# A change to a kernel

A Trainium2 kernel in raw Bass. Each change is traced through the code before it is run; then its result is given, and at the end why.

## The inputs

From the reference program:

~~~python
kernel_name = 'mk_flamingo_gated_d4_seqx_r4_766c80'
~~~

The reference program's inputs, by name, type and shape:

~~~text
x: float32 [4, 512, 512]
ctx_1024: float32 [4, 512, 256]
fside_BxSx2_0: float32 [4, 512, 2]
g_xattn: float32 [4]
g_ffn: float32 [4]
L0_xattn_Wq: float32 [512, 512]
L0_xattn_bq: float32 [512]
L0_xattn_Wk: float32 [256, 512]
L0_xattn_bk: float32 [512]
L0_xattn_Wv: float32 [256, 512]
L0_xattn_bv: float32 [512]
L0_xattn_Wkv_dca: float32 [256, 1024]
L0_xattn_bkv_dca: float32 [1024]
L0_xattn_qn_w: float32 [32]
L0_xattn_qn_b: float32 [32]
L0_xattn_kn_w: float32 [32]
L0_xattn_kn_b: float32 [32]
L0_xattn_kn_dca_w: float32 [32]
L0_xattn_kn_dca_b: float32 [32]
L0_xattn_Wo: float32 [512, 512]
L0_xattn_bo: float32 [512]
L0_ffn_up_weight: float32 [2048, 512]
L0_ffn_down_weight: float32 [512, 2048]
L0_ffn_up_scale: float32 [2048]
L0_ffn_down_scale: float32 [512]
L0_ffn_output_scale: float32 [1]
L1_xattn_Wq: float32 [128, 256]
L1_xattn_bq: float32 [128]
L1_xattn_Wk: float32 [128, 256]
L1_xattn_bk: float32 [128]
L1_ffn_weight: int8 [512, 512]
L1_ffn_w_scale: float32 [512, 1]
L1_ffn_bias: float32 [512]
L2_xattn_in_proj_w: float32 [512, 256]
L2_xattn_conv_w: float32 [512, 4]
L2_xattn_conv_b: float32 [512]
L2_xattn_x_proj_w: float32 [48, 512]
L2_xattn_dt_proj_w: float32 [512, 16]
L2_xattn_dt_proj_b: float32 [512]
L2_xattn_A_log: float32 [512, 16]
L2_xattn_D: float32 [512]
L2_ffn_gate_w: float32 [8, 512]
L2_ffn_w_gate: float32 [8, 512, 352]
L2_ffn_w_up: float32 [8, 512, 352]
L2_ffn_w_down: float32 [8, 352, 512]
L3_xattn_Wq: float32 [512, 512]
L3_xattn_Wkv: float32 [256, 1024]
L3_xattn_Wout: float32 [512, 512]
L3_xattn_bout: float32 [512]
L3_ffn_Wsh_up: float32 [2, 512, 256]
L3_ffn_Wsh_down: float32 [2, 256, 512]
L3_ffn_Wrt_up: float32 [16, 512, 256]
L3_ffn_Wrt_down: float32 [16, 256, 512]
L3_ffn_W_router: float32 [512, 16]
~~~

## The kernel

This version passes the check below. Parts that the changes do not touch are left out, as marked.

~~~python
from contextlib import ExitStack
import numpy as np
import concourse.bass as bass
from concourse import mybir
F32 = mybir.dt.float32
F16 = mybir.dt.float16
I8 = mybir.dt.int8
I32 = mybir.dt.int32
U32 = mybir.dt.uint32
ACT = mybir.ActivationFunctionType
ALU = mybir.AluOpType
AX = mybir.AxisListType
P = 128
B, S, D, C = 4, 512, 512, 256
T = B * S
NT = T // P
# ... lines 17 to 24 left out
    def __init__(self, engine, sem, base=0):
        self.engine, self.sem, self.base, self.n = engine, sem, base, 0
    def link(self, instruction):
        self.n += 1
        instruction.then_inc(self.sem, 1)
        self.engine.wait_ge(self.sem, self.base + self.n)
class Env:
    def __init__(self, nc, stack, ins):
        self.nc, self.ins, self.stack, self.names = nc, ins, stack, 0
        self.sems, self.live = [], ExitStack()
    def sem(self, name):
        self.names += 1
        handle = self.live.enter_context(self.nc.semaphore(f"{name}_{self.names}"))
        self.sems.append(handle)
        return handle
    def dma_sem(self, name):
        self.names += 1
        return self.stack.enter_context(self.nc.semaphore(f"{name}_{self.names}"))
# ... lines 43 to 52 left out
            def _(pool):
                for r in runs:
                    pool.sem_clear(r)
        self.live.close()
        self.sems, self.live = [], ExitStack()
    def keep(self, name, shape, dt):
        return self.stack.enter_context(self.nc.sbuf_tensor(name, shape, dt))
def tiles_of(nc, ctx, tag):
    def sb(name, shape, dt=F32):
        return ctx.enter_context(nc.sbuf_tensor(f"{tag}_{name}", shape, dt))
    def ps(name, shape, dt=F32):
        return ctx.enter_context(nc.psum_tensor(f"{tag}_{name}", shape, dt))
    return sb, ps
def at(tile, t):
    return tile[:, bass.ds(t, 1), :].rearrange("p a d -> p (a d)")
def row_of(ap, n):
    return ap.rearrange("(a n) -> a n", a=1).to_broadcast([P, n])
def setup_block(nc, env):
    env.x = env.keep("x_res", [P, NT, D], F32)
    env.ctx_hi = env.keep("ctx_hi", [P, KC, T], F16)
    env.ctx_lo = env.keep("ctx_lo", [P, KC, T], F16)
    env.th = env.keep("tanh_gates", [P, 8], F32)
    env.id32 = env.keep("ident32", [P, P], F32)
    env.id16 = env.keep("ident16", [P, P], F16)
    env.stats = env.keep("x_stats", [P, NT, 6], F32)
    env.eps5, env.eps6 = env.keep("eps5", [P, 1], F32), env.keep("eps6", [P, 1], F32)
    ins = env.ins
    with ExitStack() as ctx:
        sb, _ = tiles_of(nc, ctx, "su")
        ctx32 = sb("ctx32", [P, KC, T])
        graw = sb("graw", [P, 8])
        x_in, ctx_in, g_in = env.sem("x_in"), env.sem("ctx_in"), env.sem("gates_in")
        cleared, hi_done, done = env.sem("ident_cleared"), env.sem("ctx_hi_done"), env.sem("setup_done")
        block = ctx.enter_context(nc.Block())
        @block.sync
        def _(sp):
            sp.dma_start(ctx32[:], ins["ctx_t"].rearrange("(k p) t -> p k t", p=P)).then_inc(ctx_in, 16)
            sp.dma_start(graw[:, 0:4], row_of(ins["g_xattn"], 4)).then_inc(g_in, 16)
            sp.dma_start(graw[:, 4:8], row_of(ins["g_ffn"], 4)).then_inc(g_in, 16)
            sp.dma_start(env.x[:], ins["x"].rearrange("(t p) d -> p t d", p=P)).then_inc(x_in, 16)
            sp.wait_ge(x_in, 16)
        @block.gpsimd
        def _(pool):
            nc.gpsimd.memset(env.eps5[:], 1e-5).then_inc(done, 1)
            nc.gpsimd.memset(env.eps6[:], 1e-6).then_inc(done, 1)
            nc.gpsimd.memset(env.id32[:], 0.0).then_inc(cleared, 1)
            nc.gpsimd.memset(env.id16[:], 0.0).then_inc(cleared, 1)
            pool.wait_ge(cleared, 2)
            for m in (env.id32, env.id16):
                nc.gpsimd.affine_select(out=m[:], in_=m[:], compare_op=ALU.not_equal, fill=1.0, base=0,
                                        pattern=[[-1, P]], channel_multiplier=1).then_inc(done, 1)
        @block.scalar
        def _(act):
            act.wait_ge(g_in, 32)
            nc.scalar.activation(env.th[:], graw[:], ACT.Tanh).then_inc(done, 1)
            act.wait_ge(ctx_in, 16)
            nc.scalar.activation(env.ctx_hi[:], ctx32[:], ACT.Copy, scale=SC).then_inc(hi_done, 1)
        @block.vector
        def _(dve):
            dve.wait_ge(hi_done, 1)
            nc.vector.scalar_tensor_tensor(out=env.ctx_lo[:], in0=ctx32[:], scalar=SC, in1=env.ctx_hi[:],
                                           op0=ALU.mult, op1=ALU.subtract).then_inc(done, 1)
            dve.wait_ge(done, 6)
# ... lines 116 to 121 left out
        last = nc.vector.bn_aggr(out=agg[:, t, :], in_=env.stats[:, t, :])
# ... lines 123 to 125 left out
def norm_block(nc, env, y_hi, y_lo, rows=None, fresh=False):
    NY = 4
    with ExitStack() as ctx:
        env.count += 1
        sb, ps = tiles_of(nc, ctx, f"ln{env.count}")
# ... lines 131 to 137 left out
        block = ctx.enter_context(nc.Block())
        @block.sync
        def _(sp):
            if rows is not None:
                for t in range(NT):
                    sp.wait_ge(y_ready, t + 1)
                    sp.dma_start(rows[t * P:(t + 1) * P, :], y[:, t % NY, :]).then_inc(row_out[t % NY], 16)
                for i in range(NY):
                    sp.wait_ge(row_out[i], 16 * NT // NY)
# ... lines 147 to 185 left out
        def _(act):
            act.wait_ge(var_ready, 1)
            root(nc, rstd[:], agg[:, :, 1], env.eps5, P).then_inc(root_done, 1)
            for t in range(0, NT, 2):
                for u in range(2):
                    act.wait_ge(t_ready, t + u + 1)
# ... lines 192 to 200 stand in the diff
        sb, ps = tiles_of(nc, ctx, f"rt{env.count}")
        sem = env.sem
# ... lines 203 to 207 left out
        hot, hot2, tops = sb("hot", [P, NT, n_exp]), sb("hot2", [P, NT, n_exp]), sb("tops", [P, NT, 2])
        cs = sb("cs", [P, 1])
        both, tri, ones = sb("both", [P, NT, n_exp], F16), sb("tri", [P, P], F16), sb("ones", [P, P], F16)
# ... lines 211 to 225 stand in the diff
        shifted, exped, own = env.sem("logits_shifted"), env.sem("logits_exp"), env.sem("router_dve")
        block = ctx.enter_context(nc.Block())
# ... lines 228 to 230 left out
        def _(sp):
            sp.dma_start(w32[:], w_router.rearrange("(k p) e -> p k e", p=P)).then_inc(w_in, 16)
        @block.gpsimd
        def _(pool):
            nc.gpsimd.iota(rampi[:], pattern=[[1, n_exp]], base=0, channel_multiplier=0).then_inc(ramp_done, 1)
# ... lines 236 to 241 stand in the diff
            nc.gpsimd.affine_select(out=tri[:], in_=tri[:], compare_op=ALU.is_ge, fill=0.0, base=-1,
                                    pattern=[[1, P]], channel_multiplier=-1).then_inc(tri_done, 1)
        @block.scalar
        def _(act):
            act.wait_ge(w_in, 16)
            nc.scalar.activation(w_hi[:], w32[:], ACT.Copy, scale=SW).then_inc(hi_done, 1)
            act.wait_ge(shifted, 1)
            nc.scalar.activation(prob[:], logit[:], ACT.Exp).then_inc(exped, 1)
        @block.tensor
        def _(pe):
# ... lines 252 to 261 left out
            pe.wait_ge(hot_ready, 1)
            for out, m in ((p_rank, tri), (p_total, ones)):
# ... lines 264 to 278 stand in the diff
            dve.wait_ge(logit_done, 1)
            c.link(nc.vector.tensor_scalar(logit[:], pl[:], 1.0 / (SY * SW), None, ALU.mult))
            c.link(nc.vector.tensor_reduce(red[:], logit[:], AX.X, ALU.max))
            nc.vector.tensor_tensor(logit[:], logit[:], over_e(red[:]), ALU.subtract).then_inc(shifted, 1)
# ... lines 283 to 293 left out
            if renorm:
                c.link(nc.vector.tensor_tensor(red[:], top[:, :, 0], top[:, :, 1], ALU.add))
                c.link(nc.vector.reciprocal(inv[:], red[:]))
                for j in range(2):
                    last = nc.vector.tensor_tensor(tops[:, :, j], top[:, :, j], inv[:], ALU.mult)
# ... lines 299 to 311 stand in the diff
                c.link(nc.vector.tensor_tensor(before[:, t, :], before[:, t - 1, :], p_total[:, t - 1, :], ALU.add))
            c.link(nc.vector.tensor_tensor(need[:], before[:, NT - 1, :], p_total[:, NT - 1, :], ALU.add))
# ... lines 314 to 320 left out
            c.link(nc.vector.scalar_tensor_tensor(out=where[:], in0=base[:, 0:n_exp].unsqueeze(1).to_broadcast(
                [P, NT, n_exp]), scalar=float(SLOTS), in1=where[:], op0=ALU.mult, op1=ALU.add))
# ... lines 323 to 331 stand in the diff
            c.link(nc.vector.scalar_tensor_tensor(out=slotf[:], in0=tile[:], scalar=-float(P), in1=slotf[:],
                                                  op0=ALU.mult, op1=ALU.add))
            def spread(v, n):
                return v.rearrange("p t j -> p (t j)").unsqueeze(2).to_broadcast([P, 2 * NT, n])
            c.link(nc.vector.tensor_tensor(hot_p[:], ramp_pf[:].unsqueeze(1).to_broadcast([P, 2 * NT, P]),
# ... lines 337 to 345 stand in the diff
                                                      op0=ALU.is_ge, op1=ALU.add))
# ... lines 347 to 353 stand in the diff
    chunks = [min(P, inner - i) for i in range(0, inner, P)]
    NC = len(chunks)
# ... lines 356 to 358 left out
    TB = T // 512
    with ExitStack() as ctx:
        env.count += 1
        sb, ps = tiles_of(nc, ctx, f"ex{env.count}")
# ... lines 363 to 375 left out
        po = [ps(f"po{i}", [P, D]) for i in range(TPB)]
# ... lines 377 to 380 left out
        dn_done, acc_done, own = env.sem("down_done"), env.sem("acc_done"), env.sem("expert_dve")
        block = ctx.enter_context(nc.Block())
# ... lines 383 to 419 left out
        def _(pool):
            nc.gpsimd.memset(acc[:], 0.0).then_inc(acc0, 1)
# ... lines 422 to 524 left out
        def _(dve):
# ... lines 526 to 556 left out
            def add(e, tb, final):
                for j in range(TPB):
                    t = tb * TPB + j
                    r = (e * SPE + tb) * TPB + j
                    dve.wait_ge(dn_done, r + 1)
# ... lines 562 to 572 left out
            def expert(e, w, ahead):
                final = not ahead
# ... lines 575 to 584 left out
            if n_exp > 2:
                with dve.Fori(0, n_exp // EPI - 1) as i:
                    e = i * EPI
                    expert(e, 0, True)
# ... lines 589 to 596 stand in the diff
    chunks = [min(P, inner - i) for i in range(0, inner, P)]
    NC, full, rest = len(chunks), inner // P, inner % P
    n_dn = 2 if rest else 1
    smid = {"silu": 64.0, "gelu": 256.0}[kind]
# ... lines 601 to 607 stand in the diff
        up32, dn32 = sb("up32", [P, 2, n_up, KD, inner]), sb("dn32", [P, 2, NC, D])
        up16 = [sb(f"up16{h}", [P, 2, n_up, KD, inner], F16) for h in "hl"]
        dn16 = [sb(f"dn16{h}", [P, 2, NC, D], F16) for h in "hl"]
        cur, g = sb("cur", [P, 2, HS], I32), sb("g", [P, 2, HS, D])
        y16 = [sb(f"y16{h}", [P, 2, KD, SLOTS], F16) for h in "hl"]
        mid = sb("mid", [P, 2, SLOTS])
# ... lines 614 to 642 stand in the diff
        def down_pieces(t, w):
            return [t[:, w, 0:full, :]] + ([t[0:rest, w, full, :]] if rest else [])
        @block.sync
        def _(sp):
            def load(s, w, reuse):
                if reuse:
                    sp.wait_ge(up_ready, n_up * (s - 1))
                    sp.sem_inc(load_go, 1)
                    sp.wait_ge(dn_ready, n_dn * (s - 1))
                    sp.sem_inc(load_go, 1)
# ... lines 653 to 659 left out
                if rest:
                    sp.dma_start(dn32[0:rest, w, full, :],
                                 w_down[bass.ds(e, 1), full * P:inner, :].rearrange("e p n -> p (e n)")
                                 ).then_inc(dn_in[w], 16)
# ... lines 664 to 685 stand in the diff
                if reuse:
                    pool.wait_ge(g_T, s - 1)
                    pool.sem_inc(g_go, 1)
                nc.gpsimd.tensor_copy(cur[:, w, :], step_token[:, bass.ds(s * HS, HS)]).then_inc(cur_done, 1)
                pool.wait_ge(cur_done, s + 1)
                pool.sem_inc(g_go, 1)
# ... lines 692 to 721 stand in the diff
                pe.wait_ge(g_in[w], 16 * turns(s, w))
                if reuse:
# ... lines 724 to 745 left out
            def down(s, w, first):
                pe.wait_ge(dn_ready, n_dn * (s + 1))
                pe.wait_ge(lo_done, NC * (s + 1))
                for h in range(HS):
                    if not first:
                        pe.wait_ge(o_done, HS * (s - 1) + h + 1)
# ... lines 752 to 758 left out
                    last.then_inc(dn_done, 1)
            def step(s, w, first, early, last):
                if not last:
                    transposes(s + 1, 1 - w, True)
                up(s, w, first)
                if not first:
# ... lines 765 to 771 stand in the diff
                act.wait_ge(g_T, s + 1)
                if reuse:
# ... lines 774 to 776 left out
            def up_high(s, w, j, reuse):
                act.wait_ge(up_in[w], 8 * n_up * turns(s, w))
                if reuse:
                    act.wait_ge(up_done, NC * (s - 1))
                nc.scalar.activation(up16[0][:, w, j, :, :], up32[:, w, j, :, :], ACT.Copy, scale=SW).then_inc(up_hi, 1)
            def down_high(s, w, reuse):
                act.wait_ge(dn_in[w], 8 * n_dn * turns(s, w))
                if reuse:
                    act.wait_ge(dn_done, HS * (s - 1))
                for a, b in zip(down_pieces(dn16[0], w), down_pieces(dn32, w)):
                    nc.scalar.activation(a, b, ACT.Copy, scale=SW).then_inc(dn_hi, 1)
            def chunk(s, w, c, first, early):
# ... lines 789 to 797 left out
                if not early:
# ... lines 799 to 808 stand in the diff
                for c in range(NC):
                    chunk(s, w, c, first, early)
                    if not last and c < n_up:
                        up_high(s + 1, 1 - w, c, not first)
                if not first:
                    results(s - 1, 1 - w)
                if not last:
                    down_high(s + 1, 1 - w, not first)
            y_high(0, 0, False)
            for j in range(n_up):
# ... lines 819 to 825 stand in the diff
                dve.wait_ge(yh_done, s + 1)
                nc.vector.scalar_tensor_tensor(out=y16[1][:, w, :, :], in0=pT[:],
                                               scalar=SY, in1=y16[0][:, w, :, :], op0=ALU.mult, op1=ALU.subtract).then_inc(yl_done, 1)
# ... lines 829 to 833 left out
            def down_low(s, w):
                for i, (a, b, c) in enumerate(zip(*(down_pieces(t, w) for t in (dn16[1], dn32, dn16[0])))):
                    dve.wait_ge(dn_hi, n_dn * s + i + 1)
                    nc.vector.scalar_tensor_tensor(out=a, in0=b, scalar=SW, in1=c, op0=ALU.mult,
                                                   op1=ALU.subtract).then_inc(dn_ready, 1)
# ... lines 839 to 848 left out
            def step(s, w, first, early, last):
                if not last:
                    y_low(s + 1, 1 - w)
                for c in range(NC):
                    chunk(s, w, c)
                    if not last and c < n_up:
                        up_low(s + 1, 1 - w, c)
                if not last:
                    down_low(s + 1, 1 - w)
            y_low(0, 0)
            for j in range(n_up):
# ... lines 860 to 886 stand in the diff
        env.count += 1
        y_hi = ctx.enter_context(nc.sbuf_tensor(f"y_hi{env.count}", [P, KD, T], F16))
        y_lo = ctx.enter_context(nc.sbuf_tensor(f"y_lo{env.count}", [P, KD, T], F16))
        rows = nc.dram_tensor(f"normalised{index}", (T, D), F32, kind="Internal").ap()
# ... lines 891 to 911 stand in the diff
    TAIL = P if rope else P - 16
    ins = env.ins
# ... lines 914 to 916 left out
    with ExitStack() as ctx:
        env.count += 1
        sb, _ = tiles_of(nc, ctx, f"aw{env.count}")
        stage = {key: sb(f"st_{key}", [P, kk, D]) for key, _, kk in jobs}
        mean = sb("mean", [P, KD, D // 16])
        rows = sb("rows", [w["nb"], D])
# ... lines 923 to 925 left out
        sem = env.sem
        w_in = {key: sem(f"w_in_{key}") for key, _, _ in jobs}
        rows_in, small_in, rows_out = sem("bias_rows_in"), sem("small_in"), sem("bias_rows_out")
# ... lines 929 to 936 left out
        block = ctx.enter_context(nc.Block())
# ... lines 938 to 960 left out
        def _(pool):
            ch = Chain(pool, pown)
            g = nc.gpsimd
            if not rope:
                mask = w["mask"]
                ch.link(g.memset(mask[:], 1.0))
                ch.link(g.affine_select(out=mask[:, 0:1], in_=mask[:, 0:1], compare_op=ALU.is_ge, fill=0.0,
                                        base=TAIL - 1, pattern=[[0, 1]], channel_multiplier=-1))
                ch.link(g.affine_select(out=mask[:, 1:2], in_=mask[:, 1:2], compare_op=ALU.is_ge, fill=0.0,
                                        base=-TAIL, pattern=[[0, 1]], channel_multiplier=1))
# ... lines 971 to 986 left out
            if not rope:
                g.affine_select(out=crow[:, 2, :], in_=crow[:, 2, :], compare_op=ALU.is_ge, fill=0.0,
                                base=TAIL - 1, pattern=[[-1, P]], channel_multiplier=0)
                g.affine_select(out=crow[:, 3, :], in_=crow[:, 3, :], compare_op=ALU.is_ge, fill=0.0,
                                base=-TAIL, pattern=[[1, P]], channel_multiplier=0)
# ... lines 992 to 1114 left out
        last = nc.tensor.matmul(out, row, bias, start=(n == 0), stop=(n == total - 1))
# ... lines 1116 to 1128 left out
        sb, ps = tiles_of(nc, ctx, f"ap{env.count}")
# ... lines 1130 to 1140 left out
        slot, before, used = [], [], {}
# ... lines 1142 to 1146 left out
        sem = env.sem
# ... lines 1148 to 1159 left out
        block = ctx.enter_context(nc.Block())
# ... lines 1161 to 1458 left out
        sb, ps = tiles_of(nc, ctx, f"ac{env.count}")
# ... lines 1460 to 1477 left out
        psS, psM, po, px = ps("S", [P, 4, S]), ps("M", [P, 2, S]), ps("o", [P, S]), ps("x", [P, S])
        psT = px[:].rearrange("p (j q) -> p j q", q=P)
        t4 = px[:].rearrange("p (j h c) -> p j h c", h=GH, c=VC)
        sem = env.sem
# ... lines 1482 to 1493 left out
        block = ctx.enter_context(nc.Block())
# ... lines 1495 to 1507 left out
        ring, use = {}, []
# ... lines 1509 to 1557 left out
            def spread(b):
                if b:
                    pool.wait_ge(v_in[0], 16 * b)
                if b >= 2:
                    pool.wait_ge(pv_done, (b - 1) * UB)
                ch.link(g.tensor_copy(V[b % 2][:, :, :, 0:HD], Vc[:].rearrange("p j (h d) -> p j h d", d=HD)))
                g.sem_inc(v_ready, 1)
# ... lines 1565 to 1871 left out
        sb, ps = tiles_of(nc, ctx, f"ao{env.count}")
# ... lines 1873 to 1875 left out
        sem = env.sem
        a_in = [sem(f"a_in{b}") for b in range(B)]
        at_T, ah_done, al_done, wo_done, x_done = sem("attn_T"), sem("attn_hi"), sem("attn_lo"), sem("wo"), sem("x_done")
        block = ctx.enter_context(nc.Block())
        @block.sync
        def _(sp):
            for b in range(B):
                sp.dma_start(A[:, b], w["a_d"][b]).then_inc(a_in[b], 16)
# ... lines 1884 to 1905 left out
        def _(act):
            for t in range(NT):
                act.wait_ge(at_T, t + 1)
                if t >= NA:
                    act.wait_ge(wo_done, t - NA + 1)
                nc.scalar.activation(a16[:, t % NA, 0], pt[t % NA][:], ACT.Copy, scale=SA).then_inc(ah_done, 1)
# ... lines 1912 to 1930 left out
    ins = env.ins
# ... lines 1932 to 1938 left out
            return nc.dram_tensor(f"{name}{index}", shape, dt, kind="Internal").ap()
# ... lines 1940 to 1990 left out
    ins = env.ins
    th = env.th[:, 4:5]
    HS, NE = 256, 8
    NC = HS // P
    TB = NT // TPB
    NS = TB * NE
    SM = 4.0
    env.y1_stack, env.taps_stack = ExitStack(), ExitStack()
    env.y1 = [env.y1_stack.enter_context(nc.sbuf_tensor(f"y1_{h}", [P, KD, T], F16)) for h in "hl"]
    env.taps = [env.taps_stack.enter_context(nc.sbuf_tensor(f"taps_{h}", [P, TAPS, KC, D], F16, side="right"))
                for h in "hl"]
# ... lines 2002 to 2005 left out
        sb, ps = tiles_of(nc, ctx, f"f0{env.count}")
# ... lines 2007 to 2018 left out
        po = [ps(f"o{i}", [P, D]) for i in range(TPB)]
        py, pz = ps("yt", [P, KD, P]), ps("zt", [P, KD, P])
        sem = env.sem
# ... lines 2022 to 2028 left out
        dn_done, acc_done, o_read, x_done = sem("down_done"), sem("acc_done"), sem("out_read"), sem("x_done")
        block = ctx.enter_context(nc.Block())
# ... lines 2031 to 2049 left out
        def _(pool):
            pool.wait_ge(tap_in, 32)
            nc.gpsimd.tensor_scalar(cw[:], cw[:], SW, None, ALU.mult).then_inc(cw_done, 1)
            pool.wait_ge(cw_done, 1)
            for j in range(TAPS):
                if j:
                    pool.wait_ge(tap_lo, j)
                nc.gpsimd.tensor_tensor(tap[:], in32[:], cw[:, j:j + 1, :].to_broadcast([P, KC, D]), ALU.mult
                                        ).then_inc(tap_ready, 1)
                pool.wait_ge(tap_ready, j + 1)
                pool.wait_ge(tap_hi, j + 1)
                nc.gpsimd.tensor_tensor(tap_l[:, j, :, :], tap[:], tap_h[:, j, :, :], ALU.subtract).then_inc(tap_lo, 1)
# ... lines 2062 to 2274 left out
    ins = env.ins
# ... lines 2276 to 2278 left out
        sb, ps = tiles_of(nc, ctx, f"x1{env.count}")
# ... lines 2280 to 2286 left out
        pq, pe_, pt, po = ps("q", [P, 2, S]), ps("e", [P, 2, S]), ps("t", [P, 2, 4, P]), ps("o", [P, 2, S])
        sem = env.sem
# ... lines 2289 to 2291 left out
        t_done, th_done, tl_done, o_done, x_done = sem("att_T"), sem("att_hi"), sem("att_lo"), sem("out"), sem("x_done")
        block = ctx.enter_context(nc.Block())
        LAG = TPB + 2
        @block.sync
        def _(sp):
            for i, n in enumerate(("Wq1", "Wk1")):
                sp.dma_start(w32[:, i, :, :], ins[n].rearrange("(k p) d -> p k d", p=P)).then_inc(w_in, 16)
            for i, n in enumerate(("bq1", "bk1")):
                sp.dma_start(bias[:, i:i + 1], ins[n]).then_inc(w_in, 16)
# ... lines 2301 to 2440 left out
    ins = env.ins
    BIG = 12582912.0
    R, NS = 16, 16
# ... lines 2444 to 2447 left out
    env.ssm = ExitStack()
# ... lines 2449 to 2452 left out
    env.ssm_tiles = (u, delta, du, bc)
    with ExitStack() as ctx:
        env.count += 1
        sb, ps = tiles_of(nc, ctx, f"f1{env.count}")
# ... lines 2457 to 2462 left out
        o32, o16 = sb("o32", [P, 2, D]), sb("o16", [P, 2, D], F16)
# ... lines 2464 to 2468 left out
        po = [ps(f"o{i}", [P, D]) for i in range(2)]
        pu = [ps(f"u{i}", [P, S]) for i in range(2)]
        px, pd = ps("x", [P, S]), ps("d", [P, 2, S])
        sem = env.sem
        w_in, c_in, w_done, own = sem("w_in"), sem("consts_in"), sem("w_done"), sem("f1_dve")
        var_ready, root_done = sem("variances"), sem("roots")
        q_ready, t_done, t_ev, o_done = sem("q_ready"), sem("q_T"), sem("q_T_ev"), sem("out")
        scaled, biased, x_done = sem("scaled"), sem("biased"), sem("x_done")
# ... lines 2477 to 2481 left out
        block = ctx.enter_context(nc.Block())
# ... lines 2483 to 2490 left out
        def _(sp):
            sp.dma_start(cb[:], ins["conv_b_t"]).then_inc(cb_in, 16)
            sp.dma_start(w8.rearrange("p (k n) -> p k n", k=KD), ins["weight1"].rearrange("(k p) n -> p k n", p=P)
                         ).then_inc(w_in, 16)
            sp.dma_start(ws[:], row_of(ins["w_scale1"], D)).then_inc(c_in, 16)
            sp.dma_start(bias[:], row_of(ins["bias1"], D)).then_inc(c_in, 16)
            sp.dma_start(xp[:], ins["x_proj"].rearrange("(k p) r -> p k r", p=P)).then_inc(s_in, 16)
            for tile, n in ((dtw, "dt_w"), (dtb, "dt_b_t"), (dd, "D_t")):
                sp.dma_start(tile[:], ins[n]).then_inc(s_in, 16)
# ... lines 2500 to 2768 left out
def ssm_scan_block(nc, env, u, delta, du, bc):
    NS, R = 16, 16
    W = 2
    NP = KD // W
    NG = B * NP
    NU = NG * NS
    RB, RH, RC = 2, 3, 3
    LAG = 4
    with ExitStack() as ctx:
        env.count += 1
        sb, ps = tiles_of(nc, ctx, f"sc{env.count}")
# ... lines 2780 to 2784 left out
        h, hc, cs = sb("h", [P, RH, W, S]), sb("hc", [P, RC, W, S]), sb("cs", [P, 2, S])
        yt = sb("yt", [P, W, S])
        py = ps("y", [P, W, S])
        pb, pc, dA = ps("b", [P, S]), ps("c", [P, S]), ps("dA", [P, 2, W, S])
        sem = env.sem
# ... lines 2790 to 2793 left out
        y_ev, yg_done, yt_done, x_done = (sem(n) for n in ("y_ev", "y_gated", "y_T", "x_done"))
        block = ctx.enter_context(nc.Block())
# ... lines 2796 to 2802 left out
        def _(sp):
            sp.dma_start(A[:], env.ins["A_log_t"].rearrange("(c p) n -> p c n", p=P)).then_inc(a_in, 16)
# ... lines 2805 to 2878 left out
        def _(act):
# ... lines 2880 to 2883 left out
            def gates(b):
# ... lines 2885 to 2911 left out
        def _(dve):
# ... lines 2913 to 2936 left out
            def update(gp):
# ... lines 2938 to 2944 left out
                last.then_inc(x_done, 1)
# ... lines 2946 to 2963 left out
            update(NG - 1)
# ... lines 2965 to 2983 stand in the diff
            {"xattn0": layer_xattn0, "ffn0": layer_ffn0, "xattn1": layer_xattn1,
# ... lines 2985 to 2991 stand in the diff
    HS = 256
# ... lines 2993 to 3033 left out
    arrays, ins = {}, {}
    for name, a in laid_out(inputs).items():
        arrays[f"in_{name}"] = a
        ins[name] = nc.dram_tensor(f"in_{name}", a.shape, mybir.dt.from_np(a.dtype), kind="ExternalInput").ap()
# ... lines 3038 to 3041 left out
~~~

## The check

Each version is built for the chip and then run in the instruction-level simulator with its race detector on. The run must end, and the outputs must be finite and agree with the reference within bounds. A version can fail by a data race, a semaphore race, a deadlock, NaN or inf, wrong values, a read of memory that it has not written, or a refusal by the build. The simulator fills memory that was never written with NaN and refuses most reads of bytes that still belong to an earlier tile.

## Change 1, to the kernel above

~~~diff
--- before.py
+++ after.py
@@ -192,9 +192,11 @@
                     nc.scalar.activation(y_hi[:, :, (t + u) * P:(t + u + 1) * P], yt[u][:], ACT.Copy,
                                          scale=SY).then_inc(hi_ready, 1)
 SLOTS = 256
+HALVES = SLOTS // P
+GATE_LOW = 2048.0
 ROUND = 12582912.0
 def router_block(nc, env, y_hi, y_lo, w_router, n_exp, coef, routing, th, down_scale, renorm, shared):
-    gates, slot, step_expert, step_token = routing
+    step_expert, step_token, step_row, step_gate = routing
     NS = step_expert.shape[1]
     with ExitStack() as ctx:
         env.count += 1
@@ -211,15 +213,19 @@
         before, where = sb("before", [P, NT, n_exp]), sb("where", [P, NT, n_exp])
         need, base = sb("need", [P, n_exp]), sb("base", [P, n_exp + 1])
         slotf, tile = sb("slotf", [P, NT, 2]), sb("tile", [P, NT, 2])
+        top_h, top_l, rest = sb("top_h", [P, NT, 2], F16), sb("top_l", [P, NT, 2], F16), sb("rest", [P, NT, 2])
+        trash, trashf = sb("trash", [P, NS, HALVES], I32), sb("trashf", [P, 2 * NS])
+        rowf, pad = sb("rowf", [P, 2 * NS]), sb("pad", [P, 2 * NS])
         stepi, stepf, owner = sb("stepi", [P, NS], I32), sb("stepf", [P, NS]), sb("owner", [P, NS])
         token, ramp_p = sb("token", [P, NT], I32), sb("ramp_p", [P, P], I32)
         tokenf, ramp_pf = sb("tokenf", [P, NT]), sb("ramp_pf", [P, P])
         hot_p = sb("hot_p", [P, NT * 2, P], F16)
         hot_h = sb("hot_h", [P, NT * 2, 2 * NS], F16)
+        hot_t, hot_g = sb("hot_t", [P, NT * 2, 2 * NS], F16), sb("hot_g", [P, NT * 2, 2, 2 * NS], F16)
         p_rank, p_total = ps("rank", [P, NT, n_exp]), ps("total", [P, NT, n_exp])
-        p_token = ps("slot_token", [P, 2 * NS])
+        p_token, p_gate = ps("slot_token", [P, 2, 2 * NS]), ps("slot_gate", [P, 2, 2 * NS])
         tri_clear, tri_done, hot_ready, counted = sem("tri_clear"), sem("tri"), sem("one_hots"), sem("counted")
-        placed, inverted = sem("places"), sem("inverted")
+        placed, inverted, gates_placed, gates_inverted = sem("places"), sem("inverted"), sem("gate_places"), sem("gates_inv")
         pl = ps("logits", [P, NT, n_exp])
         w_in, hi_done, w_done = env.sem("router_in"), env.sem("router_hi"), env.sem("router_split")
         ramp_done, logit_done = env.sem("ramp"), env.sem("logits")
@@ -236,6 +242,7 @@
             nc.gpsimd.iota(stepi[:], pattern=[[1, NS]], base=0, channel_multiplier=0).then_inc(ramp_done, 1)
             nc.gpsimd.iota(token[:], pattern=[[P, NT]], base=0, channel_multiplier=1).then_inc(ramp_done, 1)
             nc.gpsimd.iota(ramp_p[:], pattern=[[1, P]], base=0, channel_multiplier=0).then_inc(ramp_done, 1)
+            nc.gpsimd.iota(trash[:], pattern=[[SLOTS, NS], [P, HALVES]], base=2 * T + 2, channel_multiplier=1).then_inc(ramp_done, 1)
             nc.gpsimd.memset(ones[:], 1.0).then_inc(tri_done, 1)
             nc.gpsimd.memset(tri[:], 1.0).then_inc(tri_clear, 1)
             pool.wait_ge(tri_clear, 1)
@@ -264,15 +271,23 @@
                 nc.tensor.matmul(out[:], m[:], both[:], start=True, stop=True).then_inc(counted, 1)
             pe.wait_ge(placed, 1)
             for n in range(2 * NT):
-                last = nc.tensor.matmul(p_token[:], hot_p[:, n, :], hot_h[:, n, :], start=(n == 0), stop=(n == 2 * NT - 1))
+                nc.tensor.matmul(p_token[:, 0, :], hot_p[:, n, :], hot_t[:, n, :], start=(n == 0), stop=(n == 2 * NT - 1))
+            for n in range(1, 2 * NT, 2):
+                last = nc.tensor.matmul(p_token[:, 1, :], hot_p[:, n, :], hot_h[:, n, :], start=(n == 1),
+                                        stop=(n == 2 * NT - 1))
             last.then_inc(inverted, 1)
+            pe.wait_ge(gates_placed, 1)
+            for n in range(2 * NT):
+                last = nc.tensor.matmul(p_gate[:], hot_p[:, n, :], hot_g[:, n, :, :], start=(n == 0),
+                                        stop=(n == 2 * NT - 1))
+            last.then_inc(gates_inverted, 1)
         @block.vector
         def _(dve):
             c = Chain(dve, own)
             dve.wait_ge(hi_done, 1)
             nc.vector.scalar_tensor_tensor(out=w_lo[:], in0=w32[:], scalar=SW, in1=w_hi[:], op0=ALU.mult,
                                            op1=ALU.subtract).then_inc(w_done, 1)
-            dve.wait_ge(ramp_done, 4)
+            dve.wait_ge(ramp_done, 5)
             c.link(nc.vector.tensor_copy(ramp[:], rampi[:]))
             c.link(nc.vector.tensor_scalar(cs[:], th, down_scale, None, ALU.mult))
             c.link(nc.vector.memset(coef[:], 1.0))
@@ -299,13 +314,16 @@
                     c.link(last)
             else:
                 c.link(nc.vector.tensor_copy(tops[:], top[:, :, 0:2]))
-            c.link(nc.vector.tensor_scalar(gates[:], tops[:], cs[:], None, ALU.mult))
             for j, h in enumerate((hot, hot2)):
                 c.link(nc.vector.tensor_tensor(h[:], ramp[:].unsqueeze(1).to_broadcast([P, NT, n_exp]),
                                                over_e(idxf[:, :, j]), ALU.is_equal))
             nc.vector.tensor_tensor(both[:], hot[:], hot2[:], ALU.add).then_inc(hot_ready, 1)
             c.link(nc.vector.tensor_scalar(coef[:], coef[:], cs[:], None, ALU.mult))
             c.link(nc.vector.tensor_copy(stepf[:], stepi[:]))
+            c.link(nc.vector.tensor_copy(top_h[:], tops[:]))
+            c.link(nc.vector.tensor_tensor(rest[:], tops[:], top_h[:], ALU.subtract))
+            c.link(nc.vector.tensor_scalar(top_l[:], rest[:], GATE_LOW, None, ALU.mult))
+            c.link(nc.vector.tensor_copy(trashf[:], trash[:].rearrange("p s h -> p (s h)")))
             dve.wait_ge(counted, 2)
             c.link(nc.vector.memset(before[:, 0, :], 0.0))
             for t in range(1, NT):
@@ -323,9 +341,8 @@
             for j, h in enumerate((hot, hot2)):
                 c.link(nc.vector.tensor_tensor(h[:], h[:], where[:], ALU.mult))
                 c.link(nc.vector.tensor_reduce(slotf[:, :, j], h[:], AX.X, ALU.add))
-            c.link(nc.vector.tensor_copy(slot[:], slotf[:]))
-            for i in (tokenf, token), (ramp_pf, ramp_p):
-                c.link(nc.vector.tensor_copy(i[0][:], i[1][:]))
+            c.link(nc.vector.tensor_scalar(tokenf[:], token[:], 1.0, None, ALU.add))
+            c.link(nc.vector.tensor_copy(ramp_pf[:], ramp_p[:]))
             c.link(nc.vector.tensor_scalar(tile[:], slotf[:], 1.0 / P, -(P - 1) / 2 / P, ALU.mult, ALU.add))
             c.link(nc.vector.tensor_scalar(tile[:], tile[:], ROUND, None, ALU.add))
             c.link(nc.vector.tensor_scalar(tile[:], tile[:], -ROUND, None, ALU.add))
@@ -337,9 +354,12 @@
                                            spread(slotf[:], P), ALU.is_equal))
             c.link(nc.vector.tensor_tensor(hot_h[:], ramp_pf[:, 0:2 * NS].unsqueeze(1).to_broadcast(
                 [P, 2 * NT, 2 * NS]), spread(tile[:], 2 * NS), ALU.is_equal))
-            h4 = hot_h[:].rearrange("p (t j) h -> p t (j h)", j=2)
-            nc.vector.tensor_tensor(h4, h4, tokenf[:].unsqueeze(2).to_broadcast([P, NT, 4 * NS]), ALU.mult
-                                    ).then_inc(placed, 1)
+            nc.vector.tensor_tensor(hot_t[:].rearrange("p (t j) h -> p t (j h)", j=2),
+                                    hot_h[:].rearrange("p (t j) h -> p t (j h)", j=2),
+                                    tokenf[:].unsqueeze(2).to_broadcast([P, NT, 4 * NS]), ALU.mult).then_inc(placed, 1)
+            for i, part in enumerate((top_h, top_l)):
+                last = nc.vector.tensor_tensor(hot_g[:, :, i, :], hot_h[:], spread(part[:], 2 * NS), ALU.mult)
+            last.then_inc(gates_placed, 1)
             c.link(nc.vector.memset(owner[:], 0.0))
             for e in range(1, n_exp + 1):
                 c.link(nc.vector.scalar_tensor_tensor(out=owner[:], in0=stepf[:], scalar=base[:, e:e + 1], in1=owner[:],
@@ -347,7 +367,16 @@
             c.link(nc.vector.tensor_scalar(owner[:], owner[:], float(n_exp - 1), float(shared), ALU.min, ALU.add))
             c.link(nc.vector.tensor_copy(step_expert[:], owner[:]))
             dve.wait_ge(inverted, 1)
-            c.link(nc.vector.tensor_copy(step_token[:], p_token[:]))
+            c.link(nc.vector.tensor_scalar(step_token[:], p_token[:, 0, :], -1.0, 0.0, ALU.add, ALU.max))
+            c.link(nc.vector.scalar_tensor_tensor(out=pad[:], in0=p_token[:, 0, :], scalar=0.0, in1=trashf[:],
+                                                  op0=ALU.is_equal, op1=ALU.mult))
+            c.link(nc.vector.tensor_scalar(rowf[:], p_token[:, 0, :], 2.0, -2.0, ALU.mult, ALU.add))
+            c.link(nc.vector.tensor_tensor(rowf[:], rowf[:], p_token[:, 1, :], ALU.add))
+            c.link(nc.vector.tensor_tensor(step_row[:], rowf[:], pad[:], ALU.add))
+            dve.wait_ge(gates_inverted, 1)
+            c.link(nc.vector.tensor_scalar(pad[:], p_gate[:, 1, :], 1.0 / GATE_LOW, None, ALU.mult))
+            c.link(nc.vector.tensor_tensor(pad[:], pad[:], p_gate[:, 0, :], ALU.add))
+            c.link(nc.vector.tensor_scalar(step_gate[:], pad[:], cs[:], None, ALU.mult))
 def experts_block(nc, env, y_hi, y_lo, w_up, w_down, kind, n_exp, inner, coef):
     gated, binary = kind == "silu", kind == "sign"
     n_up = 2 if gated else 1
@@ -589,8 +618,8 @@
                     expert(e + 1, 1, True)
             expert(n_exp - 2, 0, True)
             expert(n_exp - 1, 1, False)
-def routed_block(nc, env, rows, slots_out, w_up, w_down, kind, inner, routing):
-    gates, slot, step_expert, step_token = routing
+def routed_block(nc, env, rows, pairs, w_up, w_down, kind, inner, routing, final):
+    step_expert, step_token, step_row, step_gate = routing
     NS = step_expert.shape[1]
     gated = kind == "silu"
     n_up = 2 if gated else 1
@@ -601,7 +630,7 @@
     s_up = 1.0 / (SY * SW)
     HS = SLOTS // P
     passes = [(0, 0), (1, 0), (0, 1)]
-    CT = HS
+    NBK = 4
     with ExitStack() as ctx:
         env.count += 1
         sb, ps = tiles_of(nc, ctx, f"mo{env.count}")
@@ -614,29 +643,29 @@
         sil = sb("sil", [P, 2, SLOTS]) if gated else None
         mid16 = [sb(f"mid16{h}", [P, 2, NC, SLOTS], F16) for h in "hl"]
         o32 = sb("o32", [P, 2, HS, D])
-        cur_slot = sb("cur_slot", [P, 2, CT, 2], I32)
-        back = [t[:].rearrange("p w h d -> p (w h) d").rearrange("p (j u) d -> p j u d", j=2) for t in (g, o32)]
+        cur_row, cur_gate = sb("cur_row", [P, 2, HS], I32), sb("cur_gate", [P, 2, HS])
+        back = sb("back", [P, NBK, 2, D])
         pT = ps("yT", [P, KD, SLOTS])
         pu = [ps(f"pu{i}", [P, n_up, SLOTS]) for i in range(2)]
         po = [ps(f"po{i}", [P, D]) for i in range(HS)]
         sem = env.sem
         up_in, dn_in = ([sem(f"{n}{i}") for i in range(2)] for n in ("up_in", "dn_in"))
-        g_in, back_in = ([env.dma_sem(f"{n}{i}") for i in range(2)] for n in ("rows_in", "results_in"))
+        g_in, placed_rows = ([env.dma_sem(f"{n}{i}") for i in range(2)] for n in ("rows_in", "results_out"))
         up_hi, up_ready, dn_hi, dn_ready = sem("up_hi"), sem("up_split"), sem("dn_hi"), sem("dn_split")
         cur_done, g_go, g_T, yh_done, yl_done = sem("cur"), sem("gather_go"), sem("rows_T"), sem("y_hi"), sem("y_lo")
         up_done, sil_done, mid_done, hi_done, lo_done = (sem("up_done"), sem("silu"), sem("mid"), sem("mid_hi"),
                                                          sem("mid_lo"))
-        dn_done, o_done, stored, all_stored = sem("down_done"), sem("out_done"), [sem("out0"), sem("out1")], sem("stored")
-        slot_done, added = sem("slot_cur"), sem("x_added")
-        add_own, load_go = sem("add_dve"), sem("load_go")
+        dn_done, o_done, row_done, gate_done = sem("down_done"), sem("out_done"), sem("row_cur"), sem("gate_cur")
+        back_in, pair_done, x_done, x_out = [sem(f"back_in{i}") for i in range(NBK)], sem("pair"), sem("x_done"), sem("x_out")
+        load_go, act_go = sem("load_go"), sem("act_go")
         block = ctx.enter_context(nc.Block())
         def run_steps(engine, step):
-            for s in range(2):
-                step(s, s, s < 1, s < 2, False)
-            with engine.Fori(1, NS // 2 - 1) as i:
+            for s in range(4):
+                step(s, s % 2, s < 1, s < 2, False)
+            with engine.Fori(2, (NS - 2) // 2) as i:
                 step(i * 2, 0, False, False, False)
                 step(i * 2 + 1, 1, False, False, False)
-            for s in (NS - 2, NS - 1):
+            for s in range((NS - 2) // 2 * 2, NS):
                 step(s, s % 2, False, False, s == NS - 1)
         def turns(s, w):
             return s + (2 - w)
@@ -664,22 +693,24 @@
             def step(s, w, first, early, last):
                 if not (isinstance(s, int) and s + 2 >= NS):
                     load(s + 2, w, True)
-                if not first:
-                    store(s - 1, 1 - w)
-            def store(s, w):
-                sp.wait_ge(o_done, HS * (s + 1))
-                sp.sem_inc(load_go, 1)
-                sp.dma_start(slots_out[bass.ds(s * SLOTS, SLOTS), :].rearrange("(h p) d -> p h d", p=P),
-                             o32[:, w, :, :]).then_inc(stored[w], 16)
-            for w in range(2):
-                sp.sem_inc(stored[w], 16)
             load(0, 0, False)
             load(1, 1, False)
             run_steps(sp, step)
-            store(NS - 1, 1)
-            sp.wait_ge(stored[0], 16 * (NS // 2 + 1))
-            sp.wait_ge(stored[1], 16 * (NS // 2 + 1))
-            sp.sem_inc(all_stored, 1)
+            for w in range(2):
+                sp.wait_ge(placed_rows[w], 16 * HS * ((NS + 1 - w) // 2))
+            def fetch(t):
+                sp.dma_start(back[:, t % NBK, :, :], pairs[2 * t * P:2 * (t + 1) * P, :].rearrange("(p j) d -> p j d", j=2)
+                             ).then_inc(back_in[t % NBK], 16)
+            for t in range(NBK):
+                fetch(t)
+            for t in range(NT):
+                sp.wait_ge(x_done, t + 1)
+                if t + NBK < NT:
+                    fetch(t + NBK)
+                if final:
+                    sp.dma_start(env.out[t * P:(t + 1) * P, :], env.x[:, t, :]).then_inc(x_out, 16)
+            if final:
+                sp.wait_ge(x_out, 16 * NT)
         @block.gpsimd
         def _(pool):
             def gather(s, w, reuse):
@@ -692,30 +723,28 @@
                 for h in range(HS):
                     pool.indirect_dma_start(g[:, w, h, :], None, rows, bass.IndirectOffsetOnAxis(cur[:, w, h:h + 1], 0)
                                             ).then_inc(g_in[w], 16)
+            def place_rows(s, w):
+                if not (isinstance(s, int) and s < 2):
+                    pool.wait_ge(placed_rows[w], 8 * HS * (turns(s, w) - 2))
+                    pool.sem_inc(g_go, 1)
+                nc.gpsimd.tensor_copy(cur_row[:, w, :], step_row[:, bass.ds(s * HS, HS)]).then_inc(row_done, 1)
+                pool.wait_ge(row_done, s + 1)
+                pool.sem_inc(g_go, 1)
+                pool.wait_ge(o_done, HS * (s + 1))
+                pool.sem_inc(g_go, 1)
+                for h in range(HS):
+                    pool.indirect_dma_start(pairs, bass.IndirectOffsetOnAxis(cur_row[:, w, h:h + 1], 0), o32[:, w, h, :], None).then_inc(placed_rows[w], 16)
             def step(s, w, first, early, last):
-                if not last:
-                    gather(s + 1, 1 - w, not first)
+                if not (isinstance(s, int) and s + 2 >= NS):
+                    gather(s + 2, w, True)
+                if not first:
+                    place_rows(s - 1, 1 - w)
             gather(0, 0, False)
+            gather(1, 1, False)
             run_steps(pool, step)
-            pool.wait_ge(all_stored, 1)
-            def fetch(i, v, reuse):
-                if reuse:
-                    pool.wait_ge(added, (2 * i + v - 1) * CT)
-                    pool.sem_inc(g_go, 1)
-                nc.gpsimd.tensor_copy(cur_slot[:, v, :, :], slot[:, bass.ds((2 * i + v) * CT, CT), :]
-                                      ).then_inc(slot_done, 1)
-                pool.wait_ge(slot_done, 2 * i + v + 1)
-                pool.sem_inc(g_go, 1)
-                for u in range(CT):
-                    for j in range(2):
-                        pool.indirect_dma_start(back[v][:, j, u, :], None, slots_out,
-                                                bass.IndirectOffsetOnAxis(cur_slot[:, v, u, j:j + 1], 0)
-                                                ).then_inc(back_in[v], 16)
-            for v in range(2):
-                fetch(0, v, False)
-            with pool.Fori(1, NT // (2 * CT)) as i:
-                for v in range(2):
-                    fetch(i, v, True)
+            place_rows(NS - 1, (NS - 1) % 2)
+            for w in range(2):
+                pool.wait_ge(placed_rows[w], 16 * HS * ((NS + 1 - w) // 2))
         @block.tensor
         def _(pe):
             def transposes(s, w, reuse):
@@ -765,7 +794,7 @@
                     down(s - 1, 1 - w, early)
             transposes(0, 0, False)
             run_steps(pe, step)
-            down(NS - 1, 1, False)
+            down(NS - 1, (NS - 1) % 2, False)
         @block.scalar
         def _(act):
             def y_high(s, w, reuse):
@@ -799,10 +828,15 @@
                     act.wait_ge(dn_done, HS * (s - 1))
                 nc.scalar.activation(mid16[0][0:n, w, c, :], mid[0:n, q, :], ACT.Copy, scale=smid).then_inc(hi_done, 1)
             def results(s, w):
-                act.wait_ge(stored[w], 8 * turns(s, w))
+                if not (isinstance(s, int) and s < 2):
+                    act.wait_ge(placed_rows[w], 8 * HS * (turns(s, w) - 2))
+                    act.sem_inc(act_go, 1)
+                nc.scalar.activation(cur_gate[:, w, :], step_gate[:, bass.ds(s * HS, HS)], ACT.Copy).then_inc(gate_done, 1)
+                act.wait_ge(gate_done, s + 1)
+                act.sem_inc(act_go, 1)
                 for h in range(HS):
                     act.wait_ge(dn_done, HS * s + h + 1)
-                    nc.scalar.activation(o32[:, w, h, :], po[h][:], ACT.Copy).then_inc(o_done, 1)
+                    nc.scalar.activation(o32[:, w, h, :], po[h][:], ACT.Copy, scale=cur_gate[:, w, h:h + 1]).then_inc(o_done, 1)
             def step(s, w, first, early, last):
                 if not last:
                     y_high(s + 1, 1 - w, not first)
@@ -819,7 +853,7 @@
                 up_high(0, 0, j, False)
             down_high(0, 0, False)
             run_steps(act, step)
-            results(NS - 1, 1)
+            results(NS - 1, (NS - 1) % 2)
         @block.vector
         def _(dve):
             def y_low(s, w):
@@ -860,27 +894,15 @@
                 up_low(0, 0, j)
             down_low(0, 0)
             run_steps(dve, step)
-            with dve.Fori(0, NT // (2 * CT)) as i:
-                for v in range(2):
-                    dve.wait_ge(back_in[v], (i + 1) * (16 * 2 * CT))
-                    for n in range(3):
-                        for u in range(CT):
-                            t = (2 * i + v) * CT + u
-                            a, b = back[v][:, 0, u, :], back[v][:, 1, u, :]
-                            if n == 0:
-                                nc.vector.tensor_scalar(a, a, gates[:, bass.ds(t, 1), 0], None, ALU.mult
-                                                        ).then_inc(add_own, 1)
-                                continue
-                            dve.wait_ge(add_own, (2 * i + v) * (2 * CT) + (n - 1) * CT + u + 1)
-                            if n == 1:
-                                nc.vector.scalar_tensor_tensor(out=a, in0=b, scalar=gates[:, bass.ds(t, 1), 1], in1=a,
-                                                               op0=ALU.mult, op1=ALU.add).then_inc(add_own, 1)
-                            else:
-                                nc.vector.tensor_tensor(at(env.x, t), at(env.x, t), a, ALU.add).then_inc(added, 1)
-                    for u in range(CT):
-                        t = (2 * i + v) * CT + u
-                        dve.wait_ge(added, t + 1)
-                        nc.vector.bn_stats(out=at(env.stats, t), in_=at(env.x, t))
+            for t in range(NT):
+                dve.wait_ge(back_in[t % NBK], 16 * (t // NBK + 1))
+                a, b = back[:, t % NBK, 0, :], back[:, t % NBK, 1, :]
+                nc.vector.tensor_tensor(a, a, b, ALU.add).then_inc(pair_done, 1)
+                dve.wait_ge(pair_done, t + 1)
+                nc.vector.tensor_tensor(env.x[:, t, :], env.x[:, t, :], a, ALU.add).then_inc(x_done, 1)
+                if not final:
+                    dve.wait_ge(x_done, t + 1)
+                    nc.vector.bn_stats(out=env.stats[:, t, :], in_=env.x[:, t, :])
 def layer_ffn(nc, env, index):
     ins = env.ins
     with ExitStack() as ctx:
@@ -891,21 +913,22 @@
         norm_block(nc, env, y_hi, y_lo, rows, fresh=index == 2)
         th = env.th[:, 4 + index:5 + index]
         n_exp, shared = (8, 0) if index == 2 else (16, 2)
-        NS = 2 * T // SLOTS + n_exp
+        NS = (2 * T + n_exp * (SLOTS - 1)) // SLOTS
         smid = 64.0 if index == 2 else 256.0
         def keep(name, shape, dt):
             return ctx.enter_context(nc.sbuf_tensor(f"{name}{env.count}", shape, dt))
         coef = keep("coef", [P, NT, max(shared, 1)], F32)
-        routing = (keep("gates", [P, NT, 2], F32), keep("slot", [P, NT, 2], I32), keep("step_expert", [P, NS], I32),
-                   keep("step_token", [P, 2 * NS], I32))
-        slots_out = nc.dram_tensor(f"slot_results{index}", (NS * SLOTS, D), F32, kind="Internal").ap()
+        routing = (keep("step_expert", [P, NS], I32), keep("step_token", [P, 2 * NS], I32), keep("step_row", [P, 2 * NS], I32),
+                   keep("step_gate", [P, 2 * NS], F32))
+        final = index == 3
+        pairs = nc.dram_tensor(f"result_pairs{index}", (2 * T + NS * SLOTS, D), F32, kind="Internal").ap()
         router = ins["gate_w_t"] if index == 2 else ins["W_router"]
         router_block(nc, env, y_hi, y_lo, router, n_exp, coef, routing, th, 1.0 / (smid * SW), index == 2, shared)
         if index == 2:
-            routed_block(nc, env, rows, slots_out, [ins["w_gate"], ins["w_up"]], ins["w_down"], "silu", 352, routing)
+            routed_block(nc, env, rows, pairs, [ins["w_gate"], ins["w_up"]], ins["w_down"], "silu", 352, routing, final)
         else:
             experts_block(nc, env, y_hi, y_lo, [ins["exp_up"]], ins["exp_down"], "gelu", shared, 256, coef)
-            routed_block(nc, env, rows, slots_out, [ins["exp_up"]], ins["exp_down"], "gelu", 256, routing)
+            routed_block(nc, env, rows, pairs, [ins["exp_up"]], ins["exp_down"], "gelu", 256, routing, final)
 def attention_weights_block(nc, env, w, rope):
     H, HD = (32, 16) if rope else (16, 32)
     SQK, SM, SA = 64.0, 256.0, 64.0
@@ -2965,19 +2988,11 @@
 def layer_xattn2(nc, env):
     ssm_scan_block(nc, env, *env.ssm_tiles)
     env.ssm.close()
-def store_block(nc, env, out):
-    with ExitStack() as ctx:
-        stored = env.sem("out_stored")
-        block = ctx.enter_context(nc.Block())
-        @block.sync
-        def _(sp):
-            sp.dma_start(out.rearrange("(t p) d -> p t d", p=P), env.x[:]).then_inc(stored, 16)
-            sp.wait_ge(stored, 16)
 LAYERS = ("xattn0", "ffn0", "xattn1", "ffn1", "xattn2", "ffn2", "xattn3", "ffn3")
 def build_program(nc, ins, out, layers=LAYERS):
     with ExitStack() as stack:
         env = Env(nc, stack, ins)
-        env.count = 0
+        env.count, env.out = 0, out
         nc.disable_value_cache = True
         setup_block(nc, env)
         for name in layers:
@@ -2985,7 +3000,6 @@
              "ffn1": layer_ffn1, "xattn2": layer_xattn2, "ffn2": lambda n, e: layer_ffn(n, e, 2),
              "xattn3": layer_xattn3, "ffn3": lambda n, e: layer_ffn(n, e, 3)}[name](nc, env)
             env.recycle()
-        store_block(nc, env, out)
 def laid_out(v):
     a = {k: np.asarray(x) for k, x in v.items()}
     t = np.ascontiguousarray
~~~

### Trace

1. Hunks in order.
   - Router tiles: `top_h/top_l/rest`, `trash`, `rowf`, `pad`, `hot_t`, `hot_g`. `p_token` becomes [P,2,2NS], `p_gate` is new, and so are two semaphores.
   - Pool: a fifth iota, `trash`.
   - PE: two groups into `p_token`, one into `p_gate`.
   - DVE: gates are split into halves, `tokenf` is token+1, and the tail computes `step_token`, `step_row` and `step_gate`.
   - Routed block: `back` has its own storage, and `cur_row`, `cur_gate`, `placed_rows` and others appear. `run_steps` takes an odd NS too.
   - SP: `store` goes; a fetch loop and output stores arrive. Pool: `place_rows` scatters. ACT: `results` scales by the gate. DVE: the tail adds pairs.
   - `layer_ffn`: new NS and `pairs`. `store_block` goes.

2. NS and the step loop. T=2048. Index 2: (4096+8·255)//256 = 23. Index 3: (4096+16·255)//256 = 31. The sum of ceil(c/256) cannot exceed these, so no routed slot falls outside. Steps for 23: 0..3, then `Fori(2, 10)` gives 4..19, then `range(20, 23)`. For 31: 0..3, `Fori(2, 14)` gives 4..27, then 28..30. Each step runs once with parity s%2, and the closing calls use `(NS - 1) % 2` = 0.

3. Prefetch bounds. SP `load(s + 2, w, True)` and the pool's gather are skipped only for integer s with s+2≥NS. Loop maximum s=19 asks for 21, tail 20 asks for 22, and 21 and 22 skip. gather(s+2) waits `g_T` ≥ s+1, so transposes(s) has consumed `g[:, w]`, and before that it had waited `g_in[w]` for the gather DMAs that read `cur[:, w]`. gather(0) and gather(1) are issued before the loop. Every step's rows are fetched once.

4. Is `trash` read before it is written? Iotas on `ramp_done` are rampi, stepi, token, ramp_p, trash: five, and DVE now waits 5. Values are 4098+256s+128h+p; flattened index 2s+h matches the column number slot//128.

5. fp16 exactness. `hot_t` holds token+1 up to 2048, which fp16 represents exactly. `top_l` is the residue times 2048, undone by `1.0 / GATE_LOW`, so the gate keeps about 22 bits. The one-hot sums have one nonzero term each.

6. Two groups in one bank. `p_token` uses at most 2·62·4 = 496 bytes. Group 0 runs n=0..31 to its end; group 1 then starts at n=1 and stops at n=31, both odd. The Trainium skill (PSUM page) says a first matmul clears only written-bits over the bank and leaves data, so the finished column block 0 survives. `inverted` sits on the last matmul, and matmuls complete in program order.

7. Does `placed` cover `hot_p` and `hot_h`? Both are `c.link`ed, so DVE waited for them before issuing `hot_t`. `hot_g` has two writes and one increment, on the second; they are consecutive on VectorE's strict FIFO. The passing code uses the same form. A later element-wise op of equal size cannot finish ahead of the first through one pipeline.

8. Could DVE reading `p_token` collide with PE writing `p_gate`? Those overlap in time after `inverted`. They are separate `psum_tensor` tiles; if tiles were packed within a bank this would be a conflict. The allocator's rounding is not on the page. `pu` for "gelu" is [P,1,256], 1 KiB each, double buffered, which suggests bank rounding without proving it. This remains a residual doubt, not a fault shown.

9. Row arithmetic. Filled slot: 2(token+1)−2+j = 2·token+j. Empty: 0·2−2+0+4098+slot = 4096+slot, below 4096+256·NS. `step_token` for an empty slot is max(−1,0)=0, a legal gather, and its gate is 0. Each op has at most one PSUM input. `pad` is reused only after the linked `step_row`. All scatter indices are distinct, and all 4096 leading rows receive a write.

10. `placed_rows` counts. `turns(s,w)` is s+2 for even s and s+1 for odd. s=2: 16·(4−2)=32, both DMAs of step 0. s=3: turns 4, again 32. s=22: 16·22=352 = 11 prior even steps·32. Final waits: w=0 gives 32·12, w=1 gives 32·11, matching 12 even and 11 odd steps. Each new pair is issued only after the previous pair on that semaphore has landed, so no early increments can satisfy a wait.

11. `o32` and the small copies. ACT `results(s)` waits for the scatter of s−2 before writing `o32[:, w]`; for s<2 the slot is fresh, and the four-step prologue keeps results(0), (1) integer. `cur_row` has the same pool wait. `cur_gate` is written, then `gate_done` ≥ s+1 precedes its use as a [P,1] scale, whose partition is the slot within half h, the same as `po[h]`. A pointer scale is an allowed ACTIVATE operand.

12. Cycle? Pool step s: gather(s+2) needs transposes(s), run in PE step s−1; place_rows(s−1) needs ACT results(s−1) in step s, which needs PE down(s−1) and the scatter of s−3 issued in pool step s−2. PE step s needs gather(s+1), issued in pool step s−1. Every wait points backward.

13. Do two scatters into `pairs` race? The h=0 and h=1 DMAs are unordered, but their rows are disjoint by step 9. Only a detector that counts the whole declared tensor as written would object; the printed lines do not say how it treats indirect writes.

14. Fetch tail. SP waits both `placed_rows` totals before reading `pairs`. `back_in[t % 4]` reaches 16·(t//4+1); fetch(t+4) follows `x_done` ≥ t+1, after both adds have read the slot. DVE waits `pair_done` before the x add. t=15: slot 3, wait 64. With `final`, SP stores after the same `x_done` wait and ends at 256. The removed waits (`stored`, `all_stored`, `added`) guarded storage aliases that no longer exist.

15. SBUF, index 2, bytes per partition. Kept: x 32768, ctx 16384, y 32768, small items about 1900. Block: up32 22528, dn32 12288, up16 22528, dn16 12288, g 8192, y16 8192, mid 2048, sil 2048, mid16 6144, o32 8192, back 16384. Total is about 204650, against about 208 KiB, so about 8 KB is spare. The Trainium skill (SBUF page) gives that usable size. Layer-crossing stacks are taken as closed; their closing lines are partly unseen.

16. Weighing. No fault follows from the printed lines. The riskiest new access is the scatter into `pairs` with its later read by SP, closed by the distinct indices of step 9 and `sp.wait_ge(placed_rows[w], 16 * HS * ((NS + 1 - w) // 2))`. Residual doubts are PSUM tile rounding, the detector's view of indirect writes, and SBUF headroom. The forecast is a pass.

Verdict before the run: it passes the check (chance of passing: 77 in 100).

### Result

The version passed the check. It also gave the right result on a Trainium2 chip.

## Why change 1 passed

A near version failed with a data race:

~~~text
RaceCondition: Single-core race (core 0)
WRITE(result_pairs2) without proper synchronization with prior op WRITE(result_pairs2) that updates results_out0_241 to 320, but this WRITE only waited on results_out0_241 >= 288 since its last clear or decrement (1 increments before that are not counted). Both are SDMA packets (numbered per (queue, engine) ring, over the whole run, in the order their producers registered them): prior is packet #106 on SWDGE queue 0 (qPoolDynamic) engine 0; current is packet #110 on SWDGE queue 0 (qPoolDynamic) engine 0: same ring (engine 0), but no packet from #106 up to (not including) #110 carries DMB or WB [cut]
[cut]
~~~

From that version to this one:

~~~diff
--- before.py
+++ after.py
@@ -243,5 +243,5 @@
             nc.gpsimd.iota(token[:], pattern=[[P, NT]], base=0, channel_multiplier=1).then_inc(ramp_done, 1)
             nc.gpsimd.iota(ramp_p[:], pattern=[[1, P]], base=0, channel_multiplier=0).then_inc(ramp_done, 1)
-            nc.gpsimd.iota(trash[:], pattern=[[0, NS], [P, HALVES]], base=2 * T + 2, channel_multiplier=1).then_inc(ramp_done, 1)
+            nc.gpsimd.iota(trash[:], pattern=[[SLOTS, NS], [P, HALVES]], base=2 * T + 2, channel_multiplier=1).then_inc(ramp_done, 1)
             nc.gpsimd.memset(ones[:], 1.0).then_inc(tri_done, 1)
             nc.gpsimd.memset(tri[:], 1.0).then_inc(tri_clear, 1)
@@ -922,5 +922,5 @@
                    keep("step_gate", [P, 2 * NS], F32))
         final = index == 3
-        pairs = nc.dram_tensor(f"result_pairs{index}", (2 * T + SLOTS, D), F32, kind="Internal").ap()
+        pairs = nc.dram_tensor(f"result_pairs{index}", (2 * T + NS * SLOTS, D), F32, kind="Internal").ap()
         router = ins["gate_w_t"] if index == 2 else ins["W_router"]
         router_block(nc, env, y_hi, y_lo, router, n_exp, coef, routing, th, 1.0 / (smid * SW), index == 2, shared)
~~~

The scatter into `pairs` is the easiest place to break. `place_rows` waits only on its own parity's `placed_rows[w]`, so nothing makes step s+1's scatter wait for step s's. Correctness therefore rests on neighbouring steps never naming the same row.

In this version an empty slot goes to 4098 + 256s + 128h + p − 2 = 4096 + slot, from `pattern=[[SLOTS, NS], [P, HALVES]]` and `2.0, -2.0`. Routed slots take 2·token + j, below 4096. The tensor has `2 * T + NS * SLOTS` rows, so every index is distinct and in range.

The near version used `[[0, NS], ...]` and `2 * T + SLOTS`, so empty slots at the same h and p in every step shared a row. Its message names two writes to `result_pairs2`: the prior one brings `results_out0` to 320, and the current one had waited only for 288. Step 18 waits 16·18 = 288, and its second scatter brings the count to 320. The current write is likely step 19, which waits only on the other parity's semaphore.

The rule comes from the message and the DMA page: the writes of two DMAs on one ring are not ordered; a completion wait orders them.

In the near version the shared rows would hold only padding, and `fetch` reads rows below 4096, so harm on a chip is doubtful (not run).

The trace in hindsight. Steps 9 and 10 decided it: distinct indices, and per-parity waits recounted correctly (32, 32, 352; finals 384 and 352).

One step is false. Step 14 says the removed waits "guarded storage aliases that no longer exist". `stored` also guarded reuse of `o32`, and `all_stored` ordered the reads of `slots_out` after its stores. Both needs remain for `o32` and `pairs`, and the `placed_rows` waits now meet them.

Step 13 is incomplete: it compares h=0 with h=1 only, while scatters of adjacent steps are unordered too. Step 9 covers them.

The result settles the doubts on `p_token` beside `p_gate`, SBUF space and the detector's view of indirect writes, for this build. Step 8 left bank rounding open; step 15 rested partly on unseen lines.

To carry over. When a store becomes an indirect scatter whose completion waits are split by buffer parity, check that rows written by neighbouring steps, padding rows included, are all distinct, since no wait orders those DMAs.
